# A change to a kernel

A Trainium2 kernel in raw Bass. Each change is traced through the code before it is run; then its result is given, and at the end why.

## The reference

~~~python
import numpy as np
import jax
import jax.numpy as jnp
def _softmax(x, axis=-1):
    return jax.nn.softmax(x, axis=axis)
def _gelu(x):
    return jax.nn.gelu(x, approximate=True)
def _silu(x):
    return jax.nn.silu(x)
def _sigmoid(x):
    return jax.nn.sigmoid(x)
def _layernorm(x, axis=-1, eps=1e-05):
    m = jnp.mean(x, axis=axis, keepdims=True)
    v = jnp.var(x, axis=axis, keepdims=True)
    return (x - m) / jnp.sqrt(v + eps)
def _scatter_add(tgt, idx, src, axis=0):
    return tgt.at[idx].add(src)
def _segment_sum(src, seg, n):
    return jax.ops.segment_sum(src, seg, n)
kernel_name = 'mk_gnn_resnorm_d2_gnn_r32_9b8321'
def setup_inputs(seed: int=0):
    np.random.seed(seed)
    _w = jnp.asarray
    def _rec_inputs():
        import jax
        import jax.numpy as jnp
        _gk = jax.random.key(seed)
        x = -0.0003713 + 1 * jax.random.normal(jax.random.fold_in(_gk, 1), (3125, 128), jnp.float32)
        _s = jax.random.randint(jax.random.fold_in(_gk, 2), (50000,), 0, 3125, jnp.int32)
        _d = jax.random.randint(jax.random.fold_in(_gk, 3), (50000,), 0, 3125, jnp.int32)
        _loop = jnp.arange(3125, dtype=jnp.int32)
        src = jnp.concatenate([_s, _d, _loop])
        dst = jnp.concatenate([_d, _s, _loop])
        _o = jnp.argsort(dst, stable=True)
        src = src[_o]
        dst = dst[_o]
        edge_type_8 = jax.random.randint(jax.random.fold_in(_gk, 13), (103125,), 0, 8, jnp.int32)
        edge_weight = jax.random.uniform(jax.random.fold_in(_gk, 14), (103125,), jnp.float32, 0.0, 1)
        return (x, src, dst, edge_type_8, edge_weight)
    x, src, dst, edge_type_8, edge_weight = _rec_inputs()
    def _L0_gnn_setup():
        import jax, jax.numpy as jnp
        import numpy as np
        N = 3125
        E = 50000
        D = 128
        L = 3
        OUT = 128
        key = jax.random.key(seed)
        ks = jax.random.split(key, 6)
        x = jax.random.normal(ks[0], (N, D), dtype=jnp.float32)
        edge_index = jax.random.randint(ks[1], (2, E), 0, N, dtype=jnp.int64)
        s = 1.0 / np.sqrt(D)
        conv_w = jax.random.normal(ks[2], (L, D, D), dtype=jnp.float32) * s
        conv_b = jax.random.normal(ks[3], (L, D), dtype=jnp.float32) * 0.01
        lin_w = jax.random.normal(ks[4], (OUT, D * (L + 1)), dtype=jnp.float32) * (1.0 / np.sqrt(D * (L + 1)))
        lin_b = jax.random.normal(ks[5], (OUT,), dtype=jnp.float32) * 0.01
        return {'x': x, 'edge_index': edge_index, 'conv_w': conv_w, 'conv_b': conv_b, 'lin_w': lin_w, 'lin_b': lin_b}
    _L0_gnn_all = _L0_gnn_setup()
    _L0_gnn_in = {k: v for k, v in _L0_gnn_all.items() if k in ('conv_w', 'conv_b', 'lin_w', 'lin_b')}
    del _L0_gnn_all
    def _L1_gnn_setup():
        import jax, jax.numpy as jnp
        import numpy as np
        N_NODES = 50000
        N_EDGES = 25000
        N_RELS = 8
        N_BASES = 4
        IN_FEAT = 128
        OUT_FEAT = 128
        key = jax.random.key(seed)
        k = jax.random.split(key, 7)
        x = jax.random.normal(k[0], (N_NODES, IN_FEAT), dtype=jnp.float32)
        edge_norm = jax.random.uniform(k[1], (N_EDGES,), dtype=jnp.float32)
        bases = jax.random.normal(k[2], (N_BASES, IN_FEAT, OUT_FEAT), dtype=jnp.float32) * 0.05
        w_comp = jax.random.normal(k[3], (N_RELS, N_BASES), dtype=jnp.float32)
        edge_src = jax.random.randint(k[4], (N_EDGES,), 0, N_NODES, dtype=jnp.int32)
        edge_dst = jax.random.randint(k[5], (N_EDGES,), 0, N_NODES, dtype=jnp.int32)
        edge_type = jax.random.randint(k[6], (N_EDGES,), 0, N_RELS, dtype=jnp.int32)
        return {'x': x, 'edge_norm': edge_norm, 'bases': bases, 'w_comp': w_comp, 'edge_src': edge_src, 'edge_dst': edge_dst, 'edge_type': edge_type}
    _L1_gnn_all = _L1_gnn_setup()
    _L1_gnn_in = {k: v for k, v in _L1_gnn_all.items() if k in ('bases', 'w_comp')}
    del _L1_gnn_all
    return {'x': x, 'src': src, 'dst': dst, 'edge_type_8': edge_type_8, 'edge_weight': edge_weight, 'L0_gnn_conv_w': _L0_gnn_in['conv_w'], 'L0_gnn_conv_b': _L0_gnn_in['conv_b'], 'L0_gnn_lin_w': _L0_gnn_in['lin_w'], 'L0_gnn_lin_b': _L0_gnn_in['lin_b'], 'L1_gnn_bases': _L1_gnn_in['bases'], 'L1_gnn_w_comp': _L1_gnn_in['w_comp']}
def reference(x, src, dst, edge_type_8, edge_weight, L0_gnn_conv_w, L0_gnn_conv_b, L0_gnn_lin_w, L0_gnn_lin_b, L1_gnn_bases, L1_gnn_w_comp):
    import jax
    import jax.numpy as jnp
    def _L0_gnn_ref(x, edge_index, conv_w, conv_b, lin_w, lin_b):
        import jax, jax.numpy as jnp
        import numpy as np
        N = 3125
        E = 50000
        D = 128
        L = 3
        OUT = 128
        n = x.shape[0]
        loop = jnp.arange(n, dtype=edge_index.dtype)
        src = jnp.concatenate([edge_index[0], loop])
        dst = jnp.concatenate([edge_index[1], loop])
        deg = jax.ops.segment_sum(jnp.ones_like(src, dtype=x.dtype), dst, num_segments=n)
        dinv = jnp.where(deg > 0, jax.lax.rsqrt(deg), 0.0)
        norm = (dinv[src] * dinv[dst])[:, None]
        def gcn_conv(h, W, b):
            hw = h @ W.T
            msg = hw[src] * norm
            agg = jax.ops.segment_sum(msg, dst, num_segments=n)
            return agg + b
        h_list = [x]
        for l in range(conv_w.shape[0]):
            h = jax.nn.elu(gcn_conv(h_list[l], conv_w[l], conv_b[l]))
            h = h + h_list[l]
            h_list.append(h)
        node_repr = jnp.concatenate(h_list, axis=1)
        return node_repr @ lin_w.T + lin_b
    def _L1_gnn_ref(x, edge_norm, bases, w_comp, edge_src, edge_dst, edge_type):
        import jax, jax.numpy as jnp
        import numpy as np
        N_NODES = 50000
        N_EDGES = 25000
        N_RELS = 8
        N_BASES = 4
        IN_FEAT = 128
        OUT_FEAT = 128
        N = x.shape[0]
        R = w_comp.shape[0]
        W = jnp.einsum('rb,bio->rio', w_comp, bases)
        msg = x[edge_src] * edge_norm[:, None]
        seg = edge_type * N + edge_dst
        agg = jax.ops.segment_sum(msg, seg, num_segments=R * N)
        agg = agg.reshape(R, N, -1)
        out = jnp.einsum('rni,rio->no', agg, W)
        return out
    edge_index = jnp.stack([src, dst])
    x = _layernorm(x + _L0_gnn_ref(x, edge_index, L0_gnn_conv_w, L0_gnn_conv_b, L0_gnn_lin_w, L0_gnn_lin_b), axis=-1)
    x = _layernorm(x + _L1_gnn_ref(x, edge_weight, L1_gnn_bases, L1_gnn_w_comp, src, dst, edge_type_8), axis=-1)
    return x
_drawn_inputs = setup_inputs
def setup_inputs(seed=0):
    import zlib
    import numpy as np
    out = dict(_drawn_inputs(seed))
    spreads = {}
    factors = {'L0_gnn_conv_b': 3.571, 'L0_gnn_lin_b': 3.657}
    for name, (base, spread) in spreads.items():
        noise = np.random.default_rng([zlib.crc32(name.encode()), seed]).standard_normal(out[name].shape)
        drawn = base * np.exp(spread * noise) if base else spread * noise
        out[name] = jnp.asarray(drawn.astype(out[name].dtype))
    for name, factor in factors.items():
        out[name] = (out[name] * factor).astype(out[name].dtype)
    return out
~~~

## The kernel

This version passes the check below. Parts that the changes do not touch are left out, as marked.

~~~python
import concourse.bass as bass
from concourse import mybir
from contextlib import ExitStack
def build_program(nc, x, src, dst, etype, eweight, conv_w, conv_b, lin_w, lin_b, bases, w_comp, out):
    fp32, bf16 = mybir.dt.float32, mybir.dt.bfloat16
    i32, u32 = mybir.dt.int32, mybir.dt.uint32
    ALU = mybir.AluOpType
    ACT = mybir.ActivationFunctionType
    AX = mybir.AxisListType
    ds = bass.ds
    P = 128
    N, D = x.shape
    E = src.shape[0]
    LAYERS = conv_w.shape[0]
    RELS, NB = w_comp.shape
    BLK = 125
    NBLK = N // BLK
    ROWL = E // BLK
    TILES = -(-E // P)
    TPB = 33
    BT = 3
    TB = TPB // BT
    AHEAD = 4
    GB = [0, 12, 24, TPB]
    DN = 64
    DH = 16
    SN = N - DN * DH
    NCHK = -(-SN // P)
    LNODES = SN - P * (NCHK - 1)
    LTILES = -(-(LNODES * TPB) // P) + 6
    TS = TPB * (NCHK - 1) + LTILES
    PAIRS = DH * DN // 2
    DC = TS + TS % 2
    EC = DC + PAIRS
    QD = 8
    CODES = 2 * NBLK
    PG = PAIRS // P
    assert NCHK == DH + 1 and DN == 8 * QD and PAIRS == P * PG
    PADN = 4095
    assert N == NBLK * BLK and E == ROWL * BLK and 0 < LNODES <= P
    BW = 5
    QW = BW * NBLK
    WIN = 256
    WUSE = WIN - 1
    UB = 5
    NBUK = UB * P
    SSTEP = 165
    NSMP = E // SSTEP // BLK
    GRP = 4
    GN = GRP * BW
    NGRP = -(-(N // BW) // GRP)
    CH = 480
    GPC = CH // GN
    NCH = -(-N // CH)
    LASTG = NGRP - GPC * (NCH - 1)
    CW = [CH] * (NCH - 1) + [N - CH * (NCH - 1)]
    SW = [CH] * (NCH - 1) + [LASTG * GN]
    COFF = [CH * NBLK * c for c in range(NCH)]
    ADJ = COFF[-1] + NBLK * SW[-1]
    UBT = 4
    NUB = -(-NBLK // UBT)
    WN = 48
    WBACK = 21
    LO = [P * j // TPB - WBACK for j in range(TPB)]
    MAGIC = 12582912.0
    EPS = 1e-5
    BIG = 6 * P
    TAILR = TILES - BIG
    LEFT = E - (TILES - 1) * P
    ctx = ExitStack()
    with ctx:
        def sb(name, shape, dt):
            return ctx.enter_context(nc.sbuf_tensor(name, shape, dt))
        def sem(name):
            return ctx.enter_context(nc.semaphore(name))
        ps = ctx.enter_context(nc.psum_tensor("ps", [P, 8, 512], fp32))
# ... lines 77 to 97 left out
        def carve(byte, cols, dt, size):
            return arena[:, byte // 2:(byte + cols * size) // 2].bitcast(dt)
# ... lines 100 to 105 left out
        EW = UB * WIN
# ... lines 107 to 112 left out
        RAW = 7 * P
# ... lines 114 to 124 left out
        SLOTS = 4
# ... lines 126 to 136 left out
        OHC = 2 * P * GRP * 2
# ... lines 138 to 142 left out
        RB = CH * NBLK * 2
# ... lines 144 to 158 left out
        coef = carve(2 * RB + 12544, NB * EC, fp32, 4).rearrange("p (b t) -> p b t", b=NB)
        sD = [carve(at, DN * NB * NBLK, fp32, 4).rearrange("p (m n) -> p m n", n=DN) for at in (23104, 78144)]
        xb = carve(103744, NBLK * D, fp32, 4).rearrange("p (s d) -> p s d", s=NBLK)
        acc = carve(116544, NB * P, fp32, 4)
        carry = carve(118592, NB * P, fp32, 4)
        aggf = carve(120640, NB * P, fp32, 4).rearrange("p (b n) -> p b n", b=NB)
        aggD = carve(122688, NB * DN, fp32, 4).rearrange("p (b n) -> p b n", b=NB)
        bnst = carve(123712, UBT * 8, fp32, 4).rearrange("p (t s) -> p t s", t=UBT)
        mv = carve(123840, NBLK * 2, fp32, 4).rearrange("p (t s) -> p t s", s=2)
        rstd = carve(124064, NBLK, fp32, 4)
# ... lines 169 to 176 left out
        gat = carve(127360, TPB * D, fp32, 4).rearrange("p (j d) -> p j d", j=TPB)
        zeros = arena[:, 144256 // 2:144256 // 2 + 512]
# ... lines 179 to 181 left out
        MS = 4
        mov = hT[:, 0:MS * BT * NB * WN].rearrange("p (s i b w) -> p s i b w", s=MS, i=BT, b=NB)
# ... lines 184 to 204 left out
        table_d = nc.dram_tensor("table_scratch", [N, D], fp32, kind="Internal").ap()
        dinv_d = nc.dram_tensor("dinv_scratch", [NBUK * BW], fp32, kind="Internal").ap()
        start_d = nc.dram_tensor("start_scratch", [NBUK * BW], fp32, kind="Internal").ap()
        edge_d = [nc.dram_tensor(f"edge_scratch{a}", [P, TILES], dt, kind="Internal").ap()
                  for a, dt in enumerate((fp32, u32, fp32, fp32, fp32))]
        h_d = [nc.dram_tensor(f"h_scratch{l}", [P, N], fp32, kind="Internal").ap() for l in range(LAYERS)]
        x1_d = nc.dram_tensor("x1_scratch", [N, D], fp32, kind="Internal").ap()
# ... lines 212 to 259 left out
        s_x1r = sem("x1_rows_loaded")
# ... lines 261 to 275 left out
        s_se = sem("quad_copied")
# ... lines 277 to 287 left out
        s_mu = sem("tiles_done")
        s_zero = sem("zeros_made")
        s_fold = sem("chunk_folded")
        s_af = sem("chunk_sum_ready")
        s_fin = sem("chunk_transformed")
        s_fv = sem("chunk_variance")
        s_fs = sem("chunk_std")
# ... lines 295 to 325 left out
        NJ = 2 + 8 + NCH + 6
        def cover(j):
            need = min(N, (j + 1) * UBT * BLK)
            return -(-need // CH)
        def blocks_of(j):
            return range(UBT * j, min(NBLK, UBT * (j + 1)))
        def agg_bank(l, c):
            return c % 3 if l == 0 else c % 5
        block = ctx.enter_context(nc.Block())
        GC = UBT * BLK
        GW = [min(N, GC * (c + 1)) - GC * c for c in range(NUB)]
        PASSES = 1 + LAYERS + NB
        def general_sp(sp):
            sp.wait_ge(s_x1d, 16 * NUB)
            sp.wait_ge(s_zero, 4)
            sp.dma_start(hT[:, :], h_d[0]).then_inc(e_ld, 16)
            for t, a in ((g_dst, 4), (g_src, 1), (g_w, 3), (g_ty, 2)):
# ... lines 343 to 372 left out
        def general_act(act):
            act.wait_ge(e_mm, TILES + 1)
            for c in range(NUB):
                ins = nc.scalar.activation(dinv_all[:, GC * c:GC * c + GW[c]], ps[:, c, 0:GW[c]], ACT.Sqrt, bias=onesf[:, 0:1])
                ins.then_inc(e_sq, 1)
            for l in range(LAYERS):
                for c in range(NUB):
                    act.wait_ge(e_min, NUB * l + c + 1)
                    nc.scalar.activation(work[:, 1, 0:GW[c]], work[:, 1, 0:GW[c]], ACT.Exp).then_inc(e_exp, 1)
            for r in range(2):
                act.wait_ge(e_var, r + 1)
                nc.scalar.activation(g_std[0:BLK, 0:NBLK], g_mv[0:BLK, :, 1], ACT.Sqrt, bias=epst[0:BLK, 0:1]).then_inc(e_std, 1)
        def general_dve(dve, link):
            V = nc.vector
# ... lines 387 to 396 left out
            def onehots(p):
                with dve.Fori(0, TILES) as t:
                    dve.wait_ge(e_mm, t + ((TILES + 1) * p + 1))
                    if p > 0:
                        V.tensor_copy(g_idx1[:, 0:1], g_src[:, ds(t, 1)]).then_inc(e_idx, 1)
                    if p <= LAYERS:
                        V.tensor_scalar(g_hot[:, :], g_iota[:, :], g_dst[:, ds(t, 1)], None, ALU.is_equal).then_inc(e_hot, 1)
                    else:
                        co = g_coef[:, ds(t, 1), p - 1 - LAYERS]
                        V.tensor_scalar(g_hot[:, :], g_iota[:, :], g_dst[:, ds(t, 1)], co, ALU.is_equal, ALU.mult).then_inc(e_hot, 1)
                dve.wait_ge(e_mm, (TILES + 1) * (p + 1))
# ... lines 408 to 433 left out
            def take(n, j, into):
                b0, nb = blocks_of(j)[0], len(blocks_of(j))
                dve.wait_ge(e_lin, NUB * n + j + 1)
                o = into[0:BLK, b0:b0 + nb, :]
                V.tensor_tensor(o, ps[0:BLK, 7, 0:nb * D].rearrange("p (s d) -> p s d", d=D), o, ALU.add).then_inc(e_lc, 1)
            def norm(r, v):
                for s in range(NBLK):
                    link(V.bn_stats(g_bn[0:BLK, 0:6], v[0:BLK, s, :]))
                    ins = V.bn_aggr(g_mv[0:BLK, s, :], g_bn[0:BLK, 0:6])
                    ins.then_inc(e_var, 1) if s == NBLK - 1 else link(ins)
                dve.wait_ge(e_std, r + 1)
                link(V.reciprocal(g_std[0:BLK, 0:NBLK], g_std[0:BLK, 0:NBLK]))
                for s in range(NBLK):
                    ins = V.tensor_scalar(v[0:BLK, s, :], v[0:BLK, s, :], g_mv[0:BLK, s, 0:1], g_std[0:BLK, s:s + 1], ALU.subtract, ALU.mult)
                    ins.then_inc((e_x1, e_y)[r], 1) if s == NBLK - 1 else link(ins)
# ... lines 449 to 464 left out
        def general_pe(pe):
            T = nc.tensor
            pe.wait_ge(e_io, 3)
            pe.wait_ge(e_ld, 16 * 8)
            def tiles(p):
                with pe.Fori(0, TILES) as t:
                    if p > 0:
                        pe.wait_ge(e_ga[p - 1], t * 16 + 16)
                    pe.wait_ge(e_hot, t + (TILES * p + 1))
                    for c in range(NUB):
                        last = T.matmul(ps[:, c, 0:GW[c]], g_rows[:, :], g_hot[:, GC * c:GC * c + GW[c]],
                                        start=False, stop=False, skip_group_check=True)
                    last.then_inc(e_mm, 1)
            def clear():
                for c in range(NUB):
                    last = T.matmul(ps[:, c, 0:GW[c]], g_zero[:, :], g_iota[:, 0:GW[c]],
                                    start=True, stop=False, skip_group_check=True)
                last.then_inc(e_mm, 1)
# ... lines 483 to 521 left out
        def _(sp):
# ... lines 523 to 574 left out
            FULL = P * (NCHK - 1)
# ... lines 576 to 600 left out
        def _(pool):
            for a in range(4):
                nc.gpsimd.memset(raws[a][:, 6, :], PADN if a == 0 else 0).then_inc(s_pad, 1)
            nc.gpsimd.iota(thr[:, :], pattern=[[BW, NBUK]], base=0, channel_multiplier=0, allow_small_or_imprecise_dtypes=True).then_inc(s_iota, 1)
            nc.gpsimd.iota(thr_g[:, :], pattern=[[BW * P, UB]], base=0, channel_multiplier=BW, allow_small_or_imprecise_dtypes=True).then_inc(s_iota, 1)
            nc.gpsimd.iota(iota_f[:, :], pattern=[[1, P]], base=0, channel_multiplier=-1, allow_small_or_imprecise_dtypes=True).then_inc(s_iota, 1)
            nc.gpsimd.iota(iota_v[:, :, :], pattern=[[1, P], [0, 2]], base=0, channel_multiplier=0, allow_small_or_imprecise_dtypes=True).then_inc(s_iota, 1)
            nc.gpsimd.iota(baseT[:, :], pattern=[[P, TILES]], base=0, channel_multiplier=0, allow_small_or_imprecise_dtypes=True).then_inc(s_iota, 1)
            nc.gpsimd.memset(ones[:, :], 1.0).then_inc(s_const, 1)
            nc.gpsimd.memset(onesf[:, :], 1.0).then_inc(s_const, 1)
# ... lines 611 to 637 left out
            nc.gpsimd.iota(nodeD[:, :].rearrange("p (h q) -> p h q", h=DH), pattern=[[DN, DH], [2, DN // 2]],
                           base=SN, channel_multiplier=0, allow_small_or_imprecise_dtypes=True).then_inc(s_nid, 1)
            pool.wait_ge(s_wpos, 1)
            pool.wait_ge(s_agg, NCH + 1)
# ... lines 642 to 648 left out
                nc.gpsimd.tensor_copy(rawDf[a][:, :, :], rawD[a][:, :, :]).then_inc(s_wflt, 1)
            pool.wait_ge(s_agg, NCH * (LAYERS - 1) + 5)
            nc.gpsimd.iota(iota_w[:, :], pattern=[[1, CODES]], base=0, channel_multiplier=0, allow_small_or_imprecise_dtypes=True).then_inc(s_zero, 1)
            nc.gpsimd.memset(carry[:, :], 0.0).then_inc(s_zero, 1)
            pool.wait_ge(s_agg, NCH * (LAYERS - 1) + 6)
            nc.gpsimd.iota(iota_l[:, :], pattern=[[1, BLK]], base=0, channel_multiplier=0, allow_small_or_imprecise_dtypes=True).then_inc(s_zero, 1)
            nc.gpsimd.memset(zeros[:, :], 0.0).then_inc(s_zero, 1)
            pool.wait_ge(s_flag, 1)
            covered = pool.value_load(flag[0:1, 0:1], min_val=0, max_val=1)
            with pool.If(covered == 1):
                def gathers(c, first, count=TPB):
                    for g in range(sum(1 for a in GB if a < count)):
                        pool.wait_ge(s_idx, 3 * c + g + 1)
                        pool.wait_ge(s_x1d, 16 * NUB)
                        for j in range(GB[g], min(count, GB[g + 1])):
                            q = j // BT
                            if j % BT == 0:
                                if not first or q:
                                    pool.wait_ge(s_pch, c * TB + q)
                                if not first or q > AHEAD:
                                    pool.wait_ge(s_mu, c * TB + (q - AHEAD))
                                nc.gpsimd.tensor_tensor(fst[:, 12:13], epst[:, 0:1], epst[:, 0:1], ALU.add).then_inc(s_pch, 1)
                            nc.gpsimd.indirect_dma_start(out=gat[:, j, :], out_offset=None, in_=x1_d,
                                                         in_offset=bass.IndirectOffsetOnAxis(ap=idxg[:, j:j + 1], axis=0)).then_inc(s_g[j // BT], 16)
                gathers(0, True)
                with pool.Fori(1, NCHK - 1) as c:
# ... lines 675 to 679 left out
        def _(act):
# ... lines 681 to 685 left out
            def take(dest, rows, cols):
                nonlocal n
                act.wait_ge(s_job, n + 1)
                nc.scalar.copy(dest, ps[0:rows, n % 7, 0:cols]).then_inc(s_ev, 1)
                n += 1
# ... lines 691 to 716 left out
            def write_block(c, i, slot):
                region = adj[:, COFF[c]:COFF[c] + NBLK * SW[c]].rearrange("p (s n) -> p s n", s=NBLK)
                k = GPC * c + 2 * i + slot
                act.wait_ge(s_blk, k + 1)
                at = i * (2 * GN) + slot * GN
                nc.scalar.copy(region[:, :, at:at + GN], ps[:, 3 + k % SLOTS, 0:GN * NBLK].rearrange("p (n s) -> p s n", s=NBLK), saturate=False).then_inc(s_ach, 1)
                counts = ps[:, 3 + k % SLOTS, 0:GN * NBLK]
                nc.scalar.activation(above[k % SLOTS], counts, ACT.Relu, bias=minus7[:, 0:1], accum_out=over[:, k:k + 1]).then_inc(s_adj, 1)
            def parts(l, t):
                if t < NUB:
                    b0, nb = blocks_of(t)[0], len(blocks_of(t))
                    act.wait_ge(s_uf, NUB * l + t + 1)
                    nc.scalar.copy(u[0:BLK, b0:b0 + nb, 0, :], work[0:BLK, t % 3, 0:nb * D].rearrange("p (s d) -> p s d", d=D)).then_inc(s_hi, 1)
                if 0 < t <= NUB:
                    b0, nb = blocks_of(t - 1)[0], len(blocks_of(t - 1))
                    act.wait_ge(s_r1, NUB * l + t)
                    nc.scalar.copy(u[0:BLK, b0:b0 + nb, 1, :], work[0:BLK, (t - 1) % 3, 0:nb * D].rearrange("p (s d) -> p s d", d=D)).then_inc(s_mid, 1)
            def exps(l, c):
                act.wait_ge(s_rd, 2 * NCH * l + 2 * c + 2)
                nc.scalar.activation(work[:, 1, 0:CW[c]], work[:, 1, 0:CW[c]], ACT.Exp).then_inc(s_exp, 1)
# ... lines 737 to 761 left out
            for j in range(NUB + 1):
# ... lines 763 to 766 left out
                if j > 0:
                    b0, nb = blocks_of(j - 1)[0], len(blocks_of(j - 1))
                    act.wait_ge(s_shift, j)
                    for q in range(b0, b0 + nb):
                        ins = nc.scalar.activation(xb[0:BLK, q, :], xb[0:BLK, q, :], ACT.Identity, bias=shift[0:BLK, q:q + 1], scale=rstd[0:BLK, q:q + 1])
                        ins.then_inc(s_x1, 1) if q == b0 + nb - 1 else ins.then_inc(s_ach, 1)
            act.wait_ge(s_flag, 1)
            covered = act.value_load(flag[0:1, 0:1], min_val=0, max_val=1)
            with act.If(covered == 1):
                act.wait_ge(s_zero, 4)
                nc.scalar.copy(ps[:, 4, 0:CODES], iota_w[:, :]).then_inc(s_iw, 1)
                def onehots(c, k):
                    for i in range(4):
                        ins = nc.scalar.activation(hotD[:, k % 2, i, :], iota_l[:, :], ACT.Abs, bias=nloD[:, ds(c * (4 * QD) + (4 * k + i), 1)])
                        if i == 3:
                            ins.then_inc(s_abs, 1)
                        else:
                            ins.then_inc(s_ach, 1)
                    act.wait_ge(s_abs, c * QD + (k + 1))
                    hq = hotD[:, k % 2, :, :].rearrange("p i v -> p (i v)")
                    nc.scalar.activation(hq, hq, ACT.Relu, bias=onesf[:, 0:1], scale=-1.0).then_inc(s_ho, 1)
                def evict(c, k, half):
                    for w in range(2):
                        act.wait_ge(s_sb, c * (2 * QD) + (2 * k + w + 1))
                        at = 8 * k + 4 * w
                        o = sD[half][0:BLK, :, at:at + 4].rearrange("p m (n t) -> p m n t", t=2)
                        nc.scalar.copy(o, ps[0:BLK, 6 + w, 0:2 * NB * CODES].rearrange("p (n m t) -> p m n t", n=2, t=2)).then_inc(s_se, 1)
                def root(c):
                    act.wait_ge(s_fv, c + 1)
                    nc.scalar.activation(fst[:, 8:9], fst[:, 7:8], ACT.Sqrt, bias=epst[:, 0:1]).then_inc(s_fs, 1)
                def root_dense(h):
                    act.wait_ge(s_dv, h + 1)
                    nc.scalar.activation(fstD[0:DN, 8:9], fstD[0:DN, 7:8], ACT.Sqrt, bias=epst[0:DN, 0:1]).then_inc(s_dsq, 1)
                def copy_dense(h):
                    act.wait_ge(s_dp, h + 1)
                    nc.scalar.copy(aggD[:, :, :].rearrange("p b n -> p (b n)"), ps[:, 5, 0:NB * DN]).then_inc(s_da, 1)
                def chunk(c, rank, half, following=True):
                    for k in range(QD):
                        if k == 0 and rank >= 2:
                            act.wait_ge(s_dp, c - 1)
                        evict(c, k, half)
                        if k < QD - 2:
                            onehots(c, k + 2)
                        elif following:
                            onehots(c + 1, k + 2 - QD)
                        if k == 0 and rank >= 2:
                            root_dense(c - 2)
                        if k == 4 and rank >= 1:
                            root(c - 1)
                        if k == 6 and rank >= 1:
                            copy_dense(c - 1)
                onehots(0, 0)
                onehots(0, 1)
# ... lines 820 to 834 left out
        def _(dve):
            chain = [0]
            def link(ins):
                chain[0] = chain[0] + 1
                ins.then_inc(s_vch, 1)
                dve.wait_ge(s_vch, chain[0])
            def rolled(lo, hi, links, body):
                start = chain[0]
                with dve.Fori(lo, hi) as i:
                    chain[0] = (i - lo) * links + start
                    body(i)
                chain[0] = start + links * (hi - lo)
            V = nc.vector
# ... lines 848 to 908 left out
            def onehots(k, pair, first, groups=2):
                if not first:
                    dve.wait_ge(s_blk, k - (SLOTS - 2))
                for a in range(2):
                    w = (P, QW)[a]
                    codes = sT[a][:, ds(k * 8, 8 * groups)].rearrange("p (j t) -> p j t", t=2)
                    V.tensor_tensor(hot[pair][a][:, 0:GRP * groups, 0:w, :], iota_v[:, None, 0:w, :].broadcast_to([P, GRP * groups, w, 2]),
                                    codes[:, :, None, :].broadcast_to([P, GRP * groups, w, 2]), ALU.is_equal).then_inc(s_hot, 1)
            def scaled(l, t):
                b0, nb = blocks_of(t)[0], len(blocks_of(t))
                dve.wait_ge(s_w, NUB * l + t + 1)
                if t >= 3:
                    dve.wait_ge(s_u, NUB * l + t - 2)
                bank = BANK0[t] if l == 0 else 5 + t % 3
                wk = work[0:BLK, t % 3, 0:nb * D].rearrange("p (s d) -> p s d", d=D)
                V.tensor_tensor(wk, ps[0:BLK, bank, 0:nb * D].rearrange("p (s d) -> p s d", d=D),
                                dinv_col[0:BLK, b0:b0 + nb, None].broadcast_to([BLK, nb, D]), ALU.mult).then_inc(s_uf, 1)
# ... lines 926 to 1022 left out
            L = LAYERS - 1
# ... lines 1024 to 1042 left out
            for t in range(NUB + 1):
                if t < NUB:
# ... lines 1045 to 1050 left out
                    for q in range(nb):
                        ins = V.bn_aggr(mv[0:BLK, b0 + q, :], bnst[0:BLK, q, 0:6])
                        ins.then_inc(s_var, 1) if q == nb - 1 else link(ins)
                    dve.wait_ge(s_var, t + 1)
                if t > 0:
# ... lines 1056 to 1065 left out
            with dve.If(covered == 1):
                def indices(c, g, count=TPB):
                    a, w = GB[g], min(count, GB[g + 1]) - GB[g]
                    if w > 0:
                        V.tensor_copy(idxg[:, a:a + w], srcI[:, ds(c * TPB + a, w)]).then_inc(s_idx, 1)
                for g in range(3):
                    indices(0, g)
                dve.wait_ge(s_iw, 1)
                def moving(c, q, head, n=BT):
                    if q >= MS:
                        dve.wait_ge(s_mu, c * TB + (q - MS + 1))
                    elif not head and q < TB % MS:
                        dve.wait_ge(s_mu, c * TB - (TB % MS - 1 - q))
                    for i in range(n):
                        ins = V.scalar_tensor_tensor(mov[:, q % MS, i, :, :], ps[:, 4:5, 0:WN].broadcast_to([P, NB, WN]),
                                                     dl[:, ds(c * TPB + (BT * q + i), 1)],
                                                     coef[:, :, ds(c * TPB + (BT * q + i), 1)].broadcast_to([P, NB, WN]),
                                                     ALU.is_equal, ALU.mult)
                        if i == n - 1:
                            ins.then_inc(s_m, 1)
                def quad(c, k, head):
                    if not head or k >= 2:
                        dve.wait_ge(s_sb, c * (2 * QD) + (2 * k - 2))
                    for i in range(4):
                        ins = V.scalar_tensor_tensor(movD[:, k % 2, i, :, :], ps[:, 4:5, 0:CODES].broadcast_to([P, NB, CODES]),
                                                     hiD[:, ds(c * (4 * QD) + (4 * k + i), 1)],
                                                     coef[:, :, ds(c * (4 * QD) + (DC + 4 * k + i), 1)].broadcast_to([P, NB, CODES]),
                                                     ALU.is_equal, ALU.mult)
                        if i == 3:
                            ins.then_inc(s_md, 1)
                def fold(c, batches=TB):
                    dve.wait_ge(s_mu, c * TB + batches)
                    link(V.tensor_tensor(acc[:, :], ps[:, 0, 0:NB * P], carry[:, :], ALU.add))
                    V.tensor_copy(carry[:, :], ps[:, 1, 0:NB * P]).then_inc(s_fold, 1)
                    dve.wait_ge(s_fold, c + 1)
                def stats(c):
                    dve.wait_ge(s_fin, c + 1)
                    yv = ystage[:, 1, :]
                    link(V.tensor_tensor(yv, ps[:, 3, 0:D], x1r[:, ds(c, 1), :].rearrange("p s d -> p (s d)"), ALU.add))
                    link(V.bn_stats(fst[:, 0:6], yv))
                    V.memset(fst[:, 10:11], 0.0)
                    V.bn_aggr(fst[:, 6:8], fst[:, 0:6]).then_inc(s_fv, 1)
                def stats_dense(h):
                    dve.wait_ge(s_df, h + 1)
                    yv = ystageD[0:DN, 1, :]
                    link(V.tensor_tensor(yv, ps[0:DN, 3, 0:D], x1rD[0:DN, ds(h, 1), :].rearrange("p s d -> p (s d)"), ALU.add))
                    link(V.bn_stats(fstD[0:DN, 0:6], yv))
                    V.memset(fstD[0:DN, 10:11], 0.0)
                    V.bn_aggr(fstD[0:DN, 6:8], fstD[0:DN, 0:6]).then_inc(s_dv, 1)
                def norm_dense(h, first):
                    dve.wait_ge(s_dsq, h + 1)
                    link(V.reciprocal(fstD[0:DN, 9:10], fstD[0:DN, 8:9]))
                    if not first:
                        dve.wait_ge(s_dout, h * 16)
                    V.tensor_scalar(ystageD[0:DN, 0, :], ystageD[0:DN, 1, :], fstD[0:DN, 6:7], fstD[0:DN, 9:10], ALU.subtract, ALU.mult).then_inc(s_dy, 1)
                    dve.wait_ge(s_dy, h + 1)
                def norm(c, first):
                    dve.wait_ge(s_fs, c + 1)
                    link(V.reciprocal(fst[:, 9:10], fst[:, 8:9]))
                    if not first:
                        dve.wait_ge(s_out, c * 16)
                    V.tensor_scalar(ystage[:, 0, :], ystage[:, 1, :], fst[:, 6:7], fst[:, 9:10], ALU.subtract, ALU.mult).then_inc(s_y, 1)
                    dve.wait_ge(s_y, c + 1)
                def chunk(c, rank, count=TPB, following=TPB):
                    at_stats, at_norm = (7, 9) if count == TPB else (6, 6)
                    for q in range(-(-count // BT)):
                        if q == 0 and count == TPB:
                            quad(c, 0, rank == 0)
                        moving(c, q, rank == 0, min(BT, count - BT * q))
                        if q == 0 and rank >= 1:
                            indices(c, 1, count)
                            fold(c - 1)
                            indices(c, 2, count)
                        if count == TPB:
                            for k in range(1, QD):
                                if (4 * k - 1) // BT == q:
                                    quad(c, k, rank == 0)
                        if q == 2 and rank >= 2:
                            stats_dense(c - 2)
                        if q == 3 and rank >= 1:
                            dve.wait_ge(s_mu, c * TB + 2)
                            V.tensor_tensor(aggf[:, :, :].rearrange("p b n -> p (b n)"), ps[:, 2, 0:NB * P], acc[:, :], ALU.add).then_inc(s_af, 1)
                        if q == 5 and rank >= 2:
                            norm_dense(c - 2, rank == 2)
                        if q == at_stats and rank >= 1:
                            if rank == 1:
                                dve.wait_ge(s_x1r, 48)
                            stats(c - 1)
                        if q == at_norm and rank >= 1:
                            norm(c - 1, rank == 1)
                        if q == 7:
                            indices(c + 1, 0, following)
                chunk(0, 0)
                chunk(1, 1)
                chunk(2, 2)
                rolled(3, NCHK - 2, 7, lambda c: chunk(c, 3))
                chunk(NCHK - 2, 3, following=LTILES)
                chunk(NCHK - 1, 3, count=LTILES, following=0)
                fold(NCHK - 1, -(-LTILES // BT))
                V.tensor_copy(aggf[:, :, :].rearrange("p b n -> p (b n)"), acc[:, :]).then_inc(s_af, 1)
                stats_dense(DH - 1)
                norm_dense(DH - 1, False)
                stats(NCHK - 1)
# ... lines 1169 to 1173 left out
        def _(pe):
            T = nc.tensor
# ... lines 1176 to 1182 left out
            def job(parts):
                nonlocal n
                if n >= 7:
                    pe.wait_ge(s_ev, n - 6)
                for o0, o1, src_ap, rows in parts:
                    last = T.transpose(ps[0:src_ap.shape[1], n % 7, o0:o1], src_ap, ident[0:rows, 0:rows])
                last.then_inc(s_job, 1)
                n += 1
# ... lines 1191 to 1212 left out
            def products(l, j):
                bank = BANK0[j] if l == 0 else 5 + j % 3
                for q, s in enumerate(blocks_of(j)):
                    last = T.matmul(ps[0:BLK, bank, D * q:D * (q + 1)], hT[:, BLK * s:BLK * (s + 1)],
                                    wT[:, l, :], start=True, stop=True)
                last.then_inc(s_w, 1)
# ... lines 1219 to 1232 left out
            def one_row(l, c, s, k, first=False, end=False):
                region = adj[0:BLK, COFF[c]:COFF[c] + NBLK * SW[c]].rearrange("p (s n) -> p s n", s=NBLK)
                return T.matmul(ps[:, agg_bank(l, c), 0:CW[c]], u[0:BLK, s, k, :], region[:, s, 0:CW[c]],
                                start=(first and s == 0 and k == 0), stop=(end and k == 2))
            def rows(l, c, s, first=False, end=False):
                for k in range(3):
                    last = one_row(l, c, s, k, first, end)
                return last
            def own_loops(l, c):
                lo, end = CH * c, CH * c + CW[c]
                while lo < end:
                    s = lo // BLK
                    hi = min(end, BLK * (s + 1))
                    for k in range(3):
                        T.matmul(ps[:, agg_bank(l, c), lo - CH * c:hi - CH * c], u[0:BLK, s, k, :], identb[0:BLK, lo - BLK * s:hi - BLK * s],
                                 start=False, stop=False)
                    lo = hi
# ... lines 1250 to 1282 left out
            for l in range(1, LAYERS):
# ... lines 1284 to 1296 left out
                for c in range(NCH):
# ... lines 1298 to 1301 left out
                    if l == LAYERS - 1 and c == 3:
                        pe.wait_ge(s_tot, 3)
                        pe.wait_ge(s_dl, 1)
                        T.matmul(ps[0:1, 7, 0:3], onesf[:, 0:1], totals[:, 0:3], start=True, stop=True).then_inc(s_totp, 1)
                    for s in range(NBLK - 1):
                        if c == 0 and s % UBT == 0:
# ... lines 1308 to 1311 left out
                    own_loops(l, c)
                    rows(l, c, NBLK - 1, end=True).then_inc(s_agg, 1)
            pe.wait_ge(s_flag, 1)
            pe.wait_ge(s_rel, LAYERS - 1)
# ... lines 1316 to 1329 left out
            with pe.If(covered == 1):
                pe.wait_ge(s_zero, 4)
                pe.wait_ge(s_x1, NUB)
                def tile(c, j, count):
                    q = j // BT
                    if j % BT == 0:
                        pe.wait_ge(s_g[q], c * (16 * BT) + 16 * min(BT, count - j))
                        pe.wait_ge(s_m, c * TB + (q + 1))
                    cuts = [(2, LO[j], min(0, LO[j] + WN)), (0, max(0, LO[j]), min(P, LO[j] + WN)), (1, max(P, LO[j]), LO[j] + WN)]
                    off = {0: 0, 1: -P, 2: P}
                    for bank, a, b in cuts:
                        if a >= b:
                            continue
                        o = ps[:, bank, 0:NB * P].rearrange("p (b n) -> p b n", b=NB)[:, :, a + off[bank]:b + off[bank]]
                        last = T.matmul(o, gat[:, j, :], mov[:, q % MS, j % BT, :, a - LO[j]:b - LO[j]], start=False, stop=False, skip_group_check=True)
                    if j % BT == BT - 1 or j == count - 1:
                        last.then_inc(s_mu, 1)
                def half_quad(c, d, head):
                    k, w = d // 2, d % 2
                    if w == 0:
                        pe.wait_ge(s_ho, c * QD + (k + 1))
                        pe.wait_ge(s_md, c * QD + (k + 1))
                    if not head or d >= 2:
                        pe.wait_ge(s_se, c * (2 * QD) + (d - 1))
                    for i in (2 * w, 2 * w + 1):
                        at = NB * CODES * (i % 2)
                        last = T.matmul(ps[0:BLK, 6 + w, at:at + NB * CODES], hotD[:, k % 2, i, :],
                                        movD[:, k % 2, i, :, :].rearrange("p b v -> p (b v)"), start=True, stop=True)
                    last.then_inc(s_sb, 1)
                def dense(s, half):
                    last = T.matmul(ps[:, 5, 0:NB * DN].rearrange("p (b n) -> p b n", b=NB), xb[0:BLK, s, :],
                                    sD[half][0:BLK].rearrange("p (b v) n -> p b v n", b=NB)[:, :, s, :], start=(s == 0), stop=(s == NBLK - 1))
                    if s == NBLK - 1:
                        last.then_inc(s_dp, 1)
                def finish(c, rank):
                    pe.wait_ge(s_af, c + 1)
                    if rank >= 2:
                        pe.wait_ge(s_dv, c)
                    for b in range(NB):
                        last = T.matmul(ps[:, 3, 0:D], aggf[:, b, :], basesS[:, b, :], start=(b == 0), stop=(b == NB - 1))
                    last.then_inc(s_fin, 1)
                def finish_dense(h):
                    pe.wait_ge(s_da, h + 1)
                    pe.wait_ge(s_fv, h + 1)
                    for b in range(NB):
                        last = T.matmul(ps[0:DN, 3, 0:D], aggD[:, b, :], basesS[:, b, :], start=(b == 0), stop=(b == NB - 1))
                    last.then_inc(s_df, 1)
                def chunk(c, rank, half, count=TPB):
                    full = count == TPB
                    if full:
                        half_quad(c, 0, rank == 0)
                    if rank >= 1:
                        pe.wait_ge(s_se, c * (2 * QD))
                        for s in range(3):
                            dense(s, 1 - half)
                        pe.wait_ge(s_fold, c)
                    for bank in (2, 0, 1):
                        n = NB * P if rank == 0 else 2
                        T.matmul(ps[:, bank, 0:n], zeros[:, 0:P], zeros[:, 0:n], start=True, stop=False, skip_group_check=True)
                    for j in range(count):
                        tile(c, j, count)
                        if rank >= 1:
                            for s in ((j + 3,) if full else (2 * j + 3, 2 * j + 4)):
                                if s < NBLK:
                                    dense(s, 1 - half)
                        if full and j % 2 == 1 and j < 4 * QD - 1:
                            half_quad(c, (j + 1) // 2, rank == 0)
                        if j == 14 and rank >= 1:
                            finish(c - 1, rank)
                    if rank >= 1:
                        finish_dense(c - 1)
                chunk(0, 0, 0)
# ... lines 1402 to 1409 left out
_INS = ['x', 'src', 'dst', 'edge_type_8', 'edge_weight', 'L0_gnn_conv_w', 'L0_gnn_conv_b', 'L0_gnn_lin_w',
        'L0_gnn_lin_b', 'L1_gnn_bases', 'L1_gnn_w_comp']
_OUTS = [((3125, 128), 'float32')]
def kernel(**inputs):
# ... lines 1414 to 1419 left out
    for name in _INS:
        a = _np.ascontiguousarray(inputs[name])
        arrays[f"in_{name}_dram"] = a
        args.append(nc.dram_tensor(f"in_{name}_dram", a.shape, _mybir.dt.from_np(a.dtype), kind="ExternalInput").ap())
    for i, (shape, dtype) in enumerate(_OUTS):
        dt = _mybir.dt.from_np(_np.dtype(dtype))
        args.append(nc.dram_tensor(f"out_{i}_dram", shape, dt, kind="ExternalOutput").ap())
# ... lines 1427 to 1431 left out
~~~

## The check

Each version is built for the chip and then run in the instruction-level simulator with its race detector on. The run must end, and the outputs must be finite and agree with the reference within bounds. A version can fail by a data race, a semaphore race, a deadlock, NaN or inf, wrong values, a read of memory that it has not written, or a refusal by the build. The simulator fills memory that was never written with NaN and refuses most reads of bytes that still belong to an earlier tile. The race detector takes semaphore waits and drains, with what follows from them, as order. Queue order serves between TensorE's matmuls and transposes, except in the row-tile case below; on another engine it does not order a compute instruction's write after an earlier compute instruction's read, whatever the distance. It also counts as data races, when nothing orders them, two engines on one PSUM bank and 32-partition quadrant, reads included; two matmuls from different row tiles of one tiling mode into one bank and quadrant; and two Pool instructions in which different Q7 cores both read or both write the same 16 partitions, the cores being counted from each operand's start partition. A wait on an engine's compute instruction covers its earlier compute instructions. Most reads of SBUF or PSUM bytes last written under another tensor's name are refused, padding included.

## Change 1, to the kernel above

~~~diff
--- before.py
+++ after.py
@@ -62,6 +62,11 @@
     WN = 48
     WBACK = 21
     LO = [P * j // TPB - WBACK for j in range(TPB)]
+    AT = WBACK
+    ABOVE = P - WBACK
+    SPLIT = (P * BT) * 7 // TPB - WBACK
+    HB = 7
+    SPILL = LO[TPB - 1] + WN - P
     MAGIC = 12582912.0
     EPS = 1e-5
     BIG = 6 * P
@@ -159,9 +164,9 @@
         coef = carve(2 * RB + 12544, NB * EC, fp32, 4).rearrange("p (b t) -> p b t", b=NB)
         sD = [carve(at, DN * NB * NBLK, fp32, 4).rearrange("p (m n) -> p m n", n=DN) for at in (23104, 78144)]
         xb = carve(103744, NBLK * D, fp32, 4).rearrange("p (s d) -> p s d", s=NBLK)
-        acc = carve(116544, NB * P, fp32, 4)
-        carry = carve(118592, NB * P, fp32, 4)
+        carry = carve(118592, NB * P, fp32, 4).rearrange("p (b n) -> p b n", b=NB)
         aggf = carve(120640, NB * P, fp32, 4).rearrange("p (b n) -> p b n", b=NB)
+        accN = [ps[:, k, 0:NB * P].rearrange("p (b n) -> p b n", b=NB) for k in range(3)]
         aggD = carve(122688, NB * DN, fp32, 4).rearrange("p (b n) -> p b n", b=NB)
         bnst = carve(123712, UBT * 8, fp32, 4).rearrange("p (t s) -> p t s", t=UBT)
         mv = carve(123840, NBLK * 2, fp32, 4).rearrange("p (t s) -> p t s", s=2)
@@ -288,6 +293,7 @@
         s_mu = sem("tiles_done")
         s_zero = sem("zeros_made")
         s_fold = sem("chunk_folded")
+        s_low = sem("lower_places_taken")
         s_af = sem("chunk_sum_ready")
         s_fin = sem("chunk_transformed")
         s_fv = sem("chunk_variance")
@@ -649,7 +655,7 @@
                 nc.gpsimd.tensor_copy(rawDf[a][:, :, :], rawD[a][:, :, :]).then_inc(s_wflt, 1)
             pool.wait_ge(s_agg, NCH * (LAYERS - 1) + 5)
             nc.gpsimd.iota(iota_w[:, :], pattern=[[1, CODES]], base=0, channel_multiplier=0, allow_small_or_imprecise_dtypes=True).then_inc(s_zero, 1)
-            nc.gpsimd.memset(carry[:, :], 0.0).then_inc(s_zero, 1)
+            nc.gpsimd.memset(carry[:, :, :], 0.0).then_inc(s_zero, 1)
             pool.wait_ge(s_agg, NCH * (LAYERS - 1) + 6)
             nc.gpsimd.iota(iota_l[:, :], pattern=[[1, BLK]], base=0, channel_multiplier=0, allow_small_or_imprecise_dtypes=True).then_inc(s_zero, 1)
             nc.gpsimd.memset(zeros[:, :], 0.0).then_inc(s_zero, 1)
@@ -811,9 +817,8 @@
                             onehots(c + 1, k + 2 - QD)
                         if k == 0 and rank >= 2:
                             root_dense(c - 2)
-                        if k == 4 and rank >= 1:
+                        if k == 6 and rank >= 1:
                             root(c - 1)
-                        if k == 6 and rank >= 1:
                             copy_dense(c - 1)
                 onehots(0, 0)
                 onehots(0, 1)
@@ -1093,11 +1098,18 @@
                                                      ALU.is_equal, ALU.mult)
                         if i == 3:
                             ins.then_inc(s_md, 1)
-                def fold(c, batches=TB):
+                def lower(c):
+                    V.memset(aggf[:, :, ABOVE:P], 0.0)
+                    V.tensor_tensor(aggf[:, :, 0:ABOVE], accN[0][:, :, AT:P], carry[:, :, 0:ABOVE], ALU.add).then_inc(s_low, 1)
+                    dve.wait_ge(s_low, c + 1)
+                def upper(c):
+                    dve.wait_ge(s_mu, c * TB + TB)
+                    link(V.tensor_tensor(aggf[:, :, SPLIT:P], accN[1][:, :, 0:P - SPLIT], aggf[:, :, SPLIT:P], ALU.add))
+                    V.tensor_copy(carry[:, :, 0:SPILL], accN[1][:, :, P - SPLIT:P - SPLIT + SPILL]).then_inc(s_fold, 1)
+                    dve.wait_ge(s_fold, c + 1)
+                def ahead_of(c, batches):
                     dve.wait_ge(s_mu, c * TB + batches)
-                    link(V.tensor_tensor(acc[:, :], ps[:, 0, 0:NB * P], carry[:, :], ALU.add))
-                    V.tensor_copy(carry[:, :], ps[:, 1, 0:NB * P]).then_inc(s_fold, 1)
-                    dve.wait_ge(s_fold, c + 1)
+                    V.tensor_tensor(aggf[:, :, ABOVE:P], accN[0][:, :, 0:AT], aggf[:, :, ABOVE:P], ALU.add).then_inc(s_af, 1)
                 def stats(c):
                     dve.wait_ge(s_fin, c + 1)
                     yv = ystage[:, 1, :]
@@ -1127,42 +1139,47 @@
                     V.tensor_scalar(ystage[:, 0, :], ystage[:, 1, :], fst[:, 6:7], fst[:, 9:10], ALU.subtract, ALU.mult).then_inc(s_y, 1)
                     dve.wait_ge(s_y, c + 1)
                 def chunk(c, rank, count=TPB, following=TPB):
-                    at_stats, at_norm = (7, 9) if count == TPB else (6, 6)
+                    full = count == TPB
                     for q in range(-(-count // BT)):
-                        if q == 0 and count == TPB:
+                        if q == 0 and full:
                             quad(c, 0, rank == 0)
                         moving(c, q, rank == 0, min(BT, count - BT * q))
                         if q == 0 and rank >= 1:
                             indices(c, 1, count)
-                            fold(c - 1)
+                            upper(c - 1)
                             indices(c, 2, count)
-                        if count == TPB:
+                        if full:
                             for k in range(1, QD):
                                 if (4 * k - 1) // BT == q:
                                     quad(c, k, rank == 0)
                         if q == 2 and rank >= 2:
                             stats_dense(c - 2)
-                        if q == 3 and rank >= 1:
-                            dve.wait_ge(s_mu, c * TB + 2)
-                            V.tensor_tensor(aggf[:, :, :].rearrange("p b n -> p (b n)"), ps[:, 2, 0:NB * P], acc[:, :], ALU.add).then_inc(s_af, 1)
+                        if q == (8 if full else 3) and rank >= 1:
+                            ahead_of(c, HB if full else 2)
                         if q == 5 and rank >= 2:
                             norm_dense(c - 2, rank == 2)
-                        if q == at_stats and rank >= 1:
-                            if rank == 1:
-                                dve.wait_ge(s_x1r, 48)
-                            stats(c - 1)
-                        if q == at_norm and rank >= 1:
-                            norm(c - 1, rank == 1)
                         if q == 7:
                             indices(c + 1, 0, following)
+                        if q == (9 if full else 6):
+                            if rank >= 1:
+                                if rank == 1:
+                                    dve.wait_ge(s_x1r, 48)
+                                stats(c - 1)
+                            if full:
+                                if rank == 0:
+                                    dve.wait_ge(s_mu, c * TB + HB)
+                                lower(c)
+                        if q == (10 if full else 6) and rank >= 1:
+                            norm(c - 1, rank == 1)
                 chunk(0, 0)
                 chunk(1, 1)
                 chunk(2, 2)
                 rolled(3, NCHK - 2, 7, lambda c: chunk(c, 3))
                 chunk(NCHK - 2, 3, following=LTILES)
                 chunk(NCHK - 1, 3, count=LTILES, following=0)
-                fold(NCHK - 1, -(-LTILES // BT))
-                V.tensor_copy(aggf[:, :, :].rearrange("p b n -> p (b n)"), acc[:, :]).then_inc(s_af, 1)
+                lower(NCHK - 1)
+                dve.wait_ge(s_mu, (NCHK - 1) * TB + -(-LTILES // BT))
+                V.tensor_tensor(aggf[:, :, 0:ABOVE], accN[2][:, :, 0:ABOVE], aggf[:, :, 0:ABOVE], ALU.add).then_inc(s_af, 1)
                 stats_dense(DH - 1)
                 norm_dense(DH - 1, False)
                 stats(NCHK - 1)
@@ -1335,13 +1352,13 @@
                     if j % BT == 0:
                         pe.wait_ge(s_g[q], c * (16 * BT) + 16 * min(BT, count - j))
                         pe.wait_ge(s_m, c * TB + (q + 1))
-                    cuts = [(2, LO[j], min(0, LO[j] + WN)), (0, max(0, LO[j]), min(P, LO[j] + WN)), (1, max(P, LO[j]), LO[j] + WN)]
-                    off = {0: 0, 1: -P, 2: P}
-                    for bank, a, b in cuts:
-                        if a >= b:
-                            continue
-                        o = ps[:, bank, 0:NB * P].rearrange("p (b n) -> p b n", b=NB)[:, :, a + off[bank]:b + off[bank]]
-                        last = T.matmul(o, gat[:, j, :], mov[:, q % MS, j % BT, :, a - LO[j]:b - LO[j]], start=False, stop=False, skip_group_check=True)
+                    if j < (HB * BT if count == TPB else 2 * BT):
+                        bank, a = 0, LO[j] + AT
+                    elif count == TPB:
+                        bank, a = 1, LO[j] - SPLIT
+                    else:
+                        bank, a = 2, LO[j]
+                    last = T.matmul(accN[bank][:, :, a:a + WN], gat[:, j, :], mov[:, q % MS, j % BT, :, :], start=False, stop=False, skip_group_check=True)
                     if j % BT == BT - 1 or j == count - 1:
                         last.then_inc(s_mu, 1)
                 def half_quad(c, d, head):
@@ -1378,24 +1395,30 @@
                     full = count == TPB
                     if full:
                         half_quad(c, 0, rank == 0)
+                    def opened(bank):
+                        n = 2 if rank >= 1 and full else NB * P
+                        T.matmul(ps[:, bank, 0:n], zeros[:, 0:P], zeros[:, 0:n], start=True, stop=False, skip_group_check=True)
                     if rank >= 1:
-                        pe.wait_ge(s_se, c * (2 * QD))
-                        for s in range(3):
-                            dense(s, 1 - half)
-                        pe.wait_ge(s_fold, c)
-                    for bank in (2, 0, 1):
-                        n = NB * P if rank == 0 else 2
-                        T.matmul(ps[:, bank, 0:n], zeros[:, 0:P], zeros[:, 0:n], start=True, stop=False, skip_group_check=True)
+                        pe.wait_ge(s_low, c)
+                    opened(0)
+                    if rank == 0:
+                        opened(2)
                     for j in range(count):
+                        if full and j == HB * BT:
+                            if rank >= 1:
+                                pe.wait_ge(s_fold, c)
+                            opened(1)
                         tile(c, j, count)
                         if rank >= 1:
-                            for s in ((j + 3,) if full else (2 * j + 3, 2 * j + 4)):
-                                if s < NBLK:
+                            if j == 1:
+                                pe.wait_ge(s_se, c * (2 * QD))
+                            for s in ((j - 1,) if full else (2 * j - 2, 2 * j - 1)):
+                                if 0 <= s < NBLK:
                                     dense(s, 1 - half)
+                            if j == (24 if full else 13):
+                                finish(c - 1, rank)
                         if full and j % 2 == 1 and j < 4 * QD - 1:
                             half_quad(c, (j + 1) // 2, rank == 0)
-                        if j == 14 and rank >= 1:
-                            finish(c - 1, rank)
                     if rank >= 1:
                         finish_dense(c - 1)
                 chunk(0, 0, 0)
~~~

### Trace

1. Hunks in order.
- Constants AT, ABOVE, SPLIT, HB and SPILL are added.
- `acc` goes. `carry` becomes 3-D at the same bytes. `accN` names PSUM banks 0, 1 and 2.
- Semaphore `s_low` is added, and the Pool memset of `carry` is reindexed.
- ACT: `root(c - 1)` moves from k 4 to k 6, before `copy_dense`.
- DVE: `fold` becomes `lower`, `upper` and `ahead_of`. In full chunks stats moves to q 9 and norm to q 10. The tail is rewritten.
- PE: each tile makes one matmul into one bank. Banks open at new places, dense starts at j 1, and finish moves to j 24 (13 in the last chunk).

2. Numbers. SN=2101, NCHK=17, LNODES=53, LTILES=20. LO[0]=-21, LO[5]=-2, LO[6]=2, LO[19]=52, LO[20]=56, LO[21]=60, LO[32]=103. AT=21, ABOVE=107, SPLIT=60, SPILL=103+48-128=23.

3. Do the windows fit in their banks?
- Bank 0, full: a=LO+21 runs 0..77, end 125.
- Bank 1, j 21..32: a=LO-60 runs 0..43, end 91.
- Last chunk, j<6: bank 0, a 0..19, end 67. For j 6..19: bank 2, a 2..52, end 100.
All are within 128. The output is [128,4,48] and so is the moving operand.

4. Is the sum complete?
- `lower(c)` adds bank 0 columns 21..127 (places 0..106) to `carry`, and zeroes places 107..127.
- `upper` adds bank 1 columns 0..67 to places 60..127. It copies columns 68..90 (places 128..150) to carry 0..22.
- `ahead_of` adds the next chunk's columns 0..20 to places 107..127, since x-21+128 = x+107. Tiles with a negative LO are j 0..5, done after 2 batches and also after 7.
Every place is taken once. Chunk 0's columns 0..20 have no predecessor and are unused, as the old bank 2 part was.

5. Are stale columns read? For rank>=1 full chunks, `opened` writes 2 columns with start=True. The Trainium skill's PSUM page says this clears bits over the whole bank, not data, so the first tile on a column overwrites. Columns 0..124 are all covered by overlapping windows. Columns 125..127 hold the zeros that chunk 0's 512-wide opening wrote, and no later tile writes them. The last chunk reopens bank 0 with 512 zeros. Bank 1 is read only in 0..90, all written. `carry` 23..106 stays zero from the Pool memset; the DVE is behind it through `s_iw`, which ACT gives after `s_zero` 4.

6. Bank 2 is opened only in chunk 0. Is it intact at chunk 16? Its 512 columns were written as zeros with bits set. No printed chunk instruction touches it until j 6 of chunk 16, which adds onto zero. The tail reads it after `s_mu` 16*11+7=183; tile 19 is the seventh batch's last. Sound.

7. Bank 0, DVE against PE. `ahead_of(c, 7)` waits for `s_mu` 11c+7, so j 0..20 have finished, and PE is in bank 1 from j 21. `lower(c)` follows; at rank 0 it has its own wait. PE reopens bank 0 after `pe.wait_ge(s_low, c)`, which is `lower(c-1)` and covers the earlier `ahead_of`. In chunk 16 PE leaves bank 0 after j 5; `ahead_of(16, 2)` waits for 178, and `lower(16)` follows that wait. No conflict.

8. Bank 1. `upper(c-1)` waits for `s_mu` 11c while PE writes bank 0. PE reopens bank 1 at j 21 behind `pe.wait_ge(s_fold, c)`, and `upper(c-1)` brings s_fold to c. Chunk 16 never writes bank 1. Closed.

9. `aggf` hazards. The memset in `lower(c)` could overwrite what `finish(c-1)` reads. But `stats(c-1)` comes first and waits for `s_fin` c, at q 9 or, before `lower(16)`, at q 6. That chain also orders the memset after `ahead_of`'s read. `upper` reads after the `s_low` wait, which covers the memset. Its sum is linked and `s_fold` is waited for before `ahead_of`. `carry` is rewritten after the `s_low` wait and read after the `s_fold` wait. All same-engine pairs have waits.

10. Links: `rolled` is told 7. The new body has upper 1, stats 2, stats_dense 2, norm 1 and norm_dense 1, which is 7. Correct.

11. Does the late stats make a cycle, full chunk c?
- PE at j 24 needs `s_m` 11c+9 (moving 8) and `s_af` c (`ahead_of` at q 8, needing batch 7). Both come before stats.
- DVE at q 9 does quad 7, waiting for `s_sb` 16c+12, that is d 11 at j 21. PE reaches it with evicts through k 4.
- ACT at k 6 evicts d 12 and 13; d 13 is issued at j 25, after finish. Then root waits for `s_fv` c, which stats gives. copy_dense waits for `s_dp` c, which s=24 at j 25 gives.
- PE at j 27 needs evict(6, w 0) and quad 7, both ahead of root and stats. At j 30 it needs moving(10), which follows stats and `lower`.
- norm at q 10 needs `s_fs`. No cycle.

12. Last chunk: dense s=2j-2 reaches 24 at j 13, then finish(15) needs `s_af` 16 from q 3. DVE q 6 issues moving(6) before stats, so PE can end. The ACT lines for this chunk are left out, but neither root nor copy_dense depends on the other's result.

13. Dense: full s=j-1 gives 0..24 over j 1..25. The `s_se` 16c wait stands at j 1, before s=0. ACT refills that half only after `s_dp`. Bank 5's next start follows `s_da` from finish_dense. Bank 3: finish(c-1) waits for `s_dv` c-1, finish_dense for `s_fv` c. Closed.

14. `indices(c + 1, 0)` at q 7 now precedes stats. It rewrites idxg 0..11, used by batches 0..3. moving(7) waited for `s_mu` 11c+4, so those gathers have landed. Group 2 (j 24..32) is rewritten after `upper` waited for 11c. Closed.

15. `s_fold` now ends at 16 instead of 17. Printed waits ask for at most 15 (full chunks); the left-out tails of PE, ACT and DVE cannot be judged here. Operands: each DVE op has one PSUM input, 4-byte writes go to SBUF, and the memory freed by `acc` only shrinks use.

16. Nothing found fails. The riskiest access is PE reopening bank 0 without zeroing, against the DVE reads; `pe.wait_ge(s_low, c)` and the zeros left in columns 125..127 close it. The forecast is a pass, with the unseen tail lines as the remaining doubt.

Verdict before the run: it passes the check (chance of passing: 87 in 100).

### Result

The version passed the check. It also gave the right result on a Trainium2 chip.

## Why change 1 passed

A near version gave wrong values:

~~~text
output 0 (3125, 128): relative error 3.927e-02 (under 2e-2 is asked for); farthest at (2096, 17): -0.43883398175239563 for 2.9797885417938232
~~~

From that version to this one:

~~~diff
--- before.py
+++ after.py
@@ -1397,5 +1397,5 @@
                         half_quad(c, 0, rank == 0)
                     def opened(bank):
-                        n = NB * P if rank == 0 else 2
+                        n = 2 if rank >= 1 and full else NB * P
                         T.matmul(ps[:, bank, 0:n], zeros[:, 0:P], zeros[:, 0:n], start=True, stop=False, skip_group_check=True)
                     if rank >= 1:
~~~

`lower(c)` reads bank 0 columns 21 to 127 whichever tiles ran.

In full chunks, `if j < (HB * BT if count == TPB else 2 * BT):` sends tiles 0 to 20 there, covering columns 0 to 124. Columns 125 to 127 keep chunk 0's zeros. A 2-column opening is therefore enough: by the Trainium skill's PSUM page, start=True clears the whole bank's bits but not its data, and the next matmul overwrites where the bit is clear.

Chunk 16 sends only tiles 0 to 5 to bank 0, covering columns 0 to 66, because LO[5] + AT + WN = -2 + 21 + 48 = 67. `n = 2 if rank >= 1 and full else NB * P` writes zeros over all 512 columns there, so columns 67 to 127 add nothing.

In the near version, `n = NB * P if rank == 0 else 2` left chunk 15's sums in columns 67 to 124, and `lower(NCHK - 1)` added them to places 46 and up. With 53 nodes in that chunk, the affected ones are 2094 to 2100. The message's farthest element, node 2096, is place 48, read from column 69. The message prints only that one element; the range comes from the code. The near version on a chip: not run.

The trace in hindsight. The forecast was right. Step 5 decided it with "The last chunk reopens bank 0 with 512 zeros", but did not join it to step 3's "end 67": tiles stop at column 66 there, so without those zeros columns 67 to 124 would be stale.

Step 16 is incomplete rather than false. `s_low` and "the zeros left in columns 125..127", with tiles over columns 0 to 124, close the narrow reopening in full chunks, the only ones where this version uses it. The near version has both facts and fails, because it also reopens bank 0 narrowly in chunk 16; the full-width opening there is what closes that case.

Step 15 is false twice. "Printed waits ask for at most 15": `upper(15)` waits for `s_fold` 16, which it supplies itself. "each DVE op has one PSUM input": the memset in `lower` has none.

Steps 12 and 15 left the unseen ACT lines and tails open. The result settles that they neither hang nor race in the simulator, and that the outputs were right on the chip.

To carry over. When a PSUM bank is reopened by a narrow start=True matmul and read at fixed width, compare the columns read with those written in every variant of the loop, above all the short last chunk: clearing bits does not clear data.
